# A change to a kernel

A Trainium2 kernel in raw Bass. Each change is traced through the code before it is run; then its result is given, and at the end why.

## The inputs

From the reference program:

~~~python
kernel_name = 'mk_gnn_ffn_d1_gnn_r32_0107b0'
~~~

The reference program's inputs, by name, type and shape:

~~~text
x: float32 [625, 256]
src: int32 [20000]
dst: int32 [20000]
L0_gnn_W0: float32 [512, 256]
L0_gnn_b0: float32 [256]
L0_gnn_W1: float32 [512, 256]
L0_gnn_b1: float32 [256]
L0_gnn_W2: float32 [512, 256]
L0_gnn_b2: float32 [256]
L0_gnn_Wf: float32 [1024, 256]
L0_gnn_bf: float32 [256]
L0_ffn_Wg: float32 [256, 8]
L0_ffn_bg: float32 [8]
L0_ffn_W1: float32 [8, 256, 512]
L0_ffn_b1: float32 [8, 512]
L0_ffn_W2: float32 [8, 512, 256]
L0_ffn_b2: float32 [8, 256]
~~~

## The kernel

This version passes the check below. Parts that the changes do not touch are left out, as marked.

~~~python
import concourse.bass as bass
from concourse import mybir
from contextlib import ExitStack
import numpy as np
NODES = 625
EDGES = 20000
D = 256
LEVELS = 3
EXPERTS = 8
HID = 512
EPS = 1e-5
P = 128
NT = -(-NODES // P)
NPAD = NT * P
LAST = NODES - (NT - 1) * P
KC = D // P
HC = HID // P
EP = 125
ET = EDGES // EP
# ... lines 20 to 31 stand in the diff
SLOT_TILES = MAX_TILES + AHEAD
def build(nc, x, src, dst, W, B, Wf, bf, Wg, bg, W1, b1, W2, b2, out):
    f32, f32r = mybir.dt.float32, mybir.dt.float32r
    bf16, i32, i16, u32 = mybir.dt.bfloat16, mybir.dt.int32, mybir.dt.int16, mybir.dt.uint32
    ALU = mybir.AluOpType
    ACT = mybir.ActivationFunctionType
    AX = mybir.AxisListType
    ds = bass.ds
    ys_dram = nc.dram_tensor("ys_rows", [MAX_TILES * P, D], f32, kind="Internal").ap()
    ctx = ExitStack()
    with ctx:
        def sb(name, shape, dt, scope=ctx):
            return scope.enter_context(nc.sbuf_tensor(name, shape, dt))
        def sem(name):
            return ctx.enter_context(nc.semaphore(name))
# ... lines 47 to 52 left out
        ident = sb("ident", [P, P], f32)
        ones_rowf = sb("ones_rowf", [1, P], f32)
        ones_sq = sb("ones_sq", [P, P], f32r)
# ... lines 56 to 62 left out
        newton = sb("newton", [P, NT], f32)
        iota_lo = sb("iota_lo", [P, P], i16)
        gnn = ExitStack()
# ... lines 66 to 84 stand in the diff
        ys_hi = sb("ys_hi", [P, NT, 2 * D], f32r, gnn)
        ys_lo = sb("ys_lo", [P, NT, 2 * D], f32r, gnn)
# ... lines 87 to 111 stand in the diff
        b2_bc = sb("b2_bc", [P, EXPERTS, D], f32, ffn)
        x2 = sb("x2", [P, NT, D], f32, ffn)
        x2_hi = sb("x2_hi", [P, NT, D], f32r, ffn)
        x2_lo = sb("x2_lo", [P, NT, D], f32r, ffn)
        x2_t = sb("x2_t", [P, KC, NPAD], f32, ffn)
# ... lines 117 to 148 left out
        y_back = sb("y_back", [P, NT, 2, D], f32, ffn)
        ffn.close()
        bank = [ctx.enter_context(nc.psum_tensor(f"bank{i}", [P, 512], f32)) for i in range(2)]
        cnt_ps = ctx.enter_context(nc.psum_tensor("cnt_ps", [P, 1024], f32))
        bank += [cnt_ps[:, 0:512], cnt_ps[:, 512:1024]]
        bank += [ctx.enter_context(nc.psum_tensor("bank4", [P, 512], f32))]
        g_ps = [ctx.enter_context(nc.psum_tensor(f"g_ps{i}", [P, 512], f32)) for i in range(3)]
# ... lines 156 to 161 stand in the diff
        ffn_w_in = sem("ffn_w_in")
        ffn_b_in = sem("ffn_b_in")
        consts = sem("consts")
        x_zeroed = sem("x_zeroed")
        pool_chain = sem("pool_chain")
        w_split = sem("w_split")
        b_split = sem("b_split")
# ... lines 169 to 181 stand in the diff
        xn_t_done = sem("xn_t_done")
# ... lines 183 to 194 stand in the diff
        ys_hi_done = sem("ys_hi_done")
        ys_ready = sem("ys_ready")
        z_done = sem("z_done")
# ... lines 198 to 221 left out
        out_stored = sem("out_stored")
        block = ctx.enter_context(nc.Block())
        x_rows = x[0:(NT - 1) * P, :].rearrange("(t p) d -> p t d", p=P)
# ... lines 225 to 242 stand in the diff
            for i, b in enumerate(B + [bf]):
                sp.dma_start(b_rows[i:i + 1, :], b.unsqueeze(0)).then_inc(small_in, 16)
            for l in range(LEVELS + 1):
                if l:
                    sp.wait_ge(w_split, l)
                if l < LEVELS:
                    sp.dma_start(w_stage[:, 0:2, :, :],
                                 W[l].rearrange("(h k p) d -> p h k d", h=2, k=KC)).then_inc(w_in[l], 16)
                sp.dma_start(w_stage[:, 2, :, :],
                             Wf[l * D:(l + 1) * D, :].rearrange("(k p) d -> p k d", k=KC)).then_inc(w_in[l], 16)
            sp.dma_start(wg_sb[:], Wg.rearrange("(k p) e -> p k e", k=KC)).then_inc(ffn_w_in, 16)
            sp.dma_start(bg_row[:], bg.unsqueeze(0)).then_inc(ffn_w_in, 16)
            for e in range(EXPERTS):
                sp.dma_start(w1_sb[:, e, :, :], W1[e].rearrange("(k p) h -> p k h", k=KC)).then_inc(ffn_w_in, 16)
                sp.dma_start(w2_sb[:, e, :, :], W2[e].rearrange("(k p) d -> p k d", k=HC)).then_inc(ffn_w_in, 16)
# ... lines 258 to 260 left out
            sp.wait_ge(x1_ready, NT)
            for e in range(EXPERTS):
                sp.dma_start(b1_bc[:, e, :], b1[e].partition_broadcast(P)).then_inc(ffn_b_in, 16)
            sp.dma_start(b2_bc[:], b2.rearrange("e d -> (e d)").partition_broadcast(P)
                         .rearrange("p (e d) -> p e d", e=EXPERTS)).then_inc(ffn_b_in, 16)
            sp.wait_ge(route_ready, 1)
            tiles = sp.value_load(owner_i[0:1, SLOT_TILES:SLOT_TILES + 1], min_val=MIN_TILES, max_val=MAX_TILES)
            sp.wait_ge(rows_filled, 16)
            with sp.Fori(0, tiles) as s:
                sp.wait_ge(y_ready, s + 1)
                sp.dma_start(ys_dram[ds(s * P, P), :], y_sb[:, ds(s, 1), :]).then_inc(y_stored, 16)
            for t in range(NT):
                rows = P if t < NT - 1 else LAST
                sp.wait_ge(out_ready, t + 1)
                sp.dma_start(out[t * P:t * P + rows, :], x1_sb[0:rows, t, :]).then_inc(out_stored, 16)
            sp.wait_ge(out_stored, 16 * NT)
        @block.gpsimd
        def _(pool):
            n = [0]
            def chain(ins):
                n[0] += 1
                ins.then_inc(pool_chain, 1)
                pool.wait_ge(pool_chain, n[0])
            pool.memset(x_sb[:, NT - 1, :], 0.0).then_inc(x_zeroed, 1)
            chain(pool.memset(ident[:], 0.0))
            pool.affine_select(out=ident[:], in_=ident[:], compare_op=ALU.not_equal, fill=1.0, base=0,
# ... lines 287 to 308 stand in the diff
            pool.wait_ge(small_in, 16 * (LEVELS + 1))
            chain(pool.tensor_copy(b_hi[:], b_rows[:]))
            pool.tensor_tensor(b_lo[:], b_rows[:], b_hi[:].bitcast(f32), ALU.subtract).then_inc(b_split, 1)
            def split_weights(l):
                r = l % 2
                pool.wait_ge(w_in[l], 32 if l < LEVELS else 16)
                if l >= 2:
# ... lines 316 to 323 stand in the diff
                pool.wait_ge(pool_chain, n[0])
                for i, part in parts:
                    pool.tensor_tensor(w_lo[:, r, :, i * D:(i + 1) * D], part,
                                       w_hi[:, r, :, i * D:(i + 1) * D].bitcast(f32), ALU.subtract)\
                        .then_inc(pool_chain, 1)
# ... lines 329 to 344 stand in the diff
                      allow_small_or_imprecise_dtypes=True).then_inc(ffn_consts, 1)
            pool.iota(node_id[:], pattern=[[P, NT]], base=0, channel_multiplier=1,
                      allow_small_or_imprecise_dtypes=True).then_inc(ffn_consts, 1)
            pool.iota(iota_s[:], pattern=[[1, SLOT_TILES], [0, EXPERTS]], base=0, channel_multiplier=0,
                      allow_small_or_imprecise_dtypes=True).then_inc(ffn_consts, 1)
            pool.memset(zeros_e[:], 0.0).then_inc(ffn_consts, 1)
            pool.iota(iota_slot[:], pattern=[[P, SLOT_TILES], [1, P]], base=0, channel_multiplier=0,
                      allow_small_or_imprecise_dtypes=True).then_inc(ffn_consts, 1)
# ... lines 353 to 355 left out
            pool.sem_inc(rows_stored, 1)
# ... lines 357 to 365 left out
        def _(act):
            act.wait_ge(var_ready, 1)
            act.activation(std[:], var_eps[:], ACT.Sqrt).then_inc(std_ready, 1)
            for i, (h, c) in enumerate(Z_OUT):
                act.wait_ge(ht_f_done, i + 1)
                a, b = HALVES[h]
                act.copy(ht_hi[:, c, a:b], ht_f[:, c, a:b]).then_inc(ht_hi_done, 1)
            def ys_upper(l, t):
# ... lines 374 to 392 stand in the diff
                        ys_upper(l, t)
                for i, (h, c) in enumerate(Z_OUT):
                    act.wait_ge(ht_f_done, 4 * (l + 1) + i + 1)
                    a, b = HALVES[h]
                    act.copy(ht_hi[:, c, a:b], ht_f[:, c, a:b]).then_inc(ht_hi_done, 1)
            act.wait_ge(var_ready, 2)
            act.activation(std[:], var_eps[:], ACT.Sqrt).then_inc(std_ready, 1)
            for i in range(KC * NT):
                pass
            for s in range(2):
                act.wait_ge(gathered, s + 1)
                if s:
                    act.wait_ge(up_done, s)
                act.copy(xt[:], gather_ps()).then_inc(xt_ready, 1)
# ... lines 407 to 410 left out
            tiles = act.value_load(owner_i[0:1, SLOT_TILES:SLOT_TILES + 1], min_val=MIN_TILES, max_val=MAX_TILES)
            with act.Fori(0, tiles) as s:
# ... lines 413 to 416 left out
                act.copy(xt[:], gather_ps()).then_inc(xt_ready, 1)
        @block.vector
        def _(dve):
            n = [0]
            def chain(ins):
                n[0] += 1
                ins.then_inc(vec, 1)
                dve.wait_ge(vec, n[0])
            def layer_norm_stats(tile_of, round_):
# ... lines 426 to 431 left out
                dve.tensor_scalar(var_eps[:], mv[:, :, 1], EPS, None, ALU.add).then_inc(var_ready, 1)
# ... lines 433 to 435 left out
                chain(dve.tensor_tensor(newton[:], newton[:], var_eps[:], ALU.mult))
                chain(dve.tensor_scalar(newton[:], newton[:], -0.5, 1.5, ALU.mult, ALU.add))
                chain(dve.tensor_tensor(rstd[:], rstd[:], newton[:], ALU.mult))
            dve.wait_ge(edges_in, 32)
            dve.tensor_single_scalar(hi_nat[:], src_nat[:], 7, ALU.arith_shift_right).then_inc(vec, 1)
            chain_after = dve.tensor_single_scalar(lo_nat[:], src_nat[:], P - 1, ALU.bitwise_and)
            n[0] += 1
            chain(chain_after)
# ... lines 444 to 486 stand in the diff
                dve.tensor_scalar(xn[:, t, :], x_sb[:, t, :], mv[:, t, 0:1], rstd[:, t:t + 1],
                                  ALU.subtract, ALU.mult).then_inc(xn_ready, 1)
            def ht_lower(i):
                h, c = Z_OUT[i % 4]
                a, b = HALVES[h]
                dve.wait_ge(ht_hi_done, i + 1)
                dve.tensor_tensor(ht_lo[:, c, a:b], ht_f[:, c, a:b], ht_hi[:, c, a:b].bitcast(f32),
                                  ALU.subtract).then_inc(ht_ready, 1)
            def ys_lower(l, t):
                k = l * NT + t
                dve.wait_ge(ys_hi_done, k + 1)
                dve.tensor_tensor(ys_lo[:, t, :], bank[ys_bank(l, t)][:, :], ys_hi[:, t, :].bitcast(f32),
                                  ALU.subtract).then_inc(ys_ready, 1)
            for i, (h, c) in enumerate(Z_OUT):
                dve.wait_ge(xn_t_done, i + 1)
                a, b = HALVES[h]
# ... lines 503 to 537 stand in the diff
                        ys_lower(l, t)
                for i, (h, c) in enumerate(Z_OUT):
                    a, b = HALVES[h]
                    dve.wait_ge(z_done, 4 * l + i + 1)
                    dve.scalar_tensor_tensor(ht_f[:, c, a:b], bank[i][:, 0:b - a], 0.0, rdeg[:, a:b],
                                             ALU.max, ALU.mult).then_inc(ht_f_done, 1)
                    ht_lower(4 * (l + 1) + i)
            dve.wait_ge(g_done, 1)
            for t in range(NT):
                dve.tensor_tensor(x1_sb[:, t, :], g_tile(t), x_sb[:, t, :], ALU.add).then_inc(x1_ready, 1)
            dve.wait_ge(x1_ready, NT)
            layer_norm_stats(lambda t: x1_sb[:, t, :], 2)
            for t in range(NT):
                dve.tensor_scalar(x2[:, t, :], x1_sb[:, t, :], mv[:, t, 0:1], rstd[:, t:t + 1],
                                  ALU.subtract, ALU.mult).then_inc(x2_ready, 1)
# ... lines 553 to 555 left out
            for i in range(NT):
                dve.wait_ge(x2_t_ps, i + 1)
                dve.tensor_copy(x2_t[:, :, i * P:(i + 1) * P],
                                bank[i % 2][:, 0:D].rearrange("p (k s) -> p k s", k=KC)).then_inc(x2_t_ready, 1)
# ... lines 560 to 570 left out
            for k in range(2):
                last = dve.tensor_tensor(pick[:, k, :, :], iota_e[:], best_f[:, :, k:k + 1].broadcast_to((P, NT, EXPERTS)),
# ... lines 573 to 615 left out
            for k in range(2):
                last = dve.tensor_tensor(slot_pick[:, k, :, :], pick[:, k, :, :], slot[:], ALU.mult)
# ... lines 618 to 627 left out
            with dve.Fori(0, tiles) as s:
                dve.wait_ge(t_done, s + 1)
                dve.tensor_copy(h_t[:], bank[2].rearrange("p (k s) -> p k s", k=HC)).then_inc(h_t_ready, 1)
# ... lines 631 to 646 left out
        def _(pe):
            def exact3(out_, lhs, rhs, first, last):
                (lh, ll), (rh, rl) = lhs, rhs
                pe.matmul(out_, lh, rh, start=first, stop=False, skip_group_check=True)
                pe.matmul(out_, lh, rl, start=False, stop=False, skip_group_check=True)
                return pe.matmul(out_, ll, rh, start=False, stop=last, skip_group_check=True)
            pe.wait_ge(consts, 1)
            pe.wait_ge(edge_nat_done, 2)
            for a in range(2):
                for j in range(EH):
# ... lines 657 to 673 stand in the diff
                last.then_inc(xn_t_done, 1)
            def ys_product(l, t):
                r, cols, o = l % 2, slice(t * P, (t + 1) * P), bank[ys_bank(l, t)]
                for k in range(KC):
                    exact3(o[:, :], (ht_hi[:, k, cols], ht_lo[:, k, cols]),
                           (w_hi[:, r, k, 0:2 * D], w_lo[:, r, k, 0:2 * D]), k == 0, False)
                pe.matmul(o[:, D:2 * D], row_pick[:, l, :], b_hi[:], start=False, stop=False,
                          skip_group_check=True)
                pe.matmul(o[:, D:2 * D], row_pick[:, l, :], b_lo[:], start=False, stop=True,
                          skip_group_check=True).then_inc(ys_done, 1)
            def g_product(l, t):
                r, cols = l % 2, slice(t * P, (t + 1) * P)
                for k in range(KC):
                    last = exact3(g_tile(t), (ht_hi[:, k, cols], ht_lo[:, k, cols]),
                                  (w_hi[:, r, k, 2 * D:], w_lo[:, r, k, 2 * D:]), False,
                                  l == LEVELS and k == KC - 1)
                return last
            pe.wait_ge(b_split, 2)
            for t in range(NT):
                pe.matmul(g_tile(t), row_pick[:, LEVELS, :], b_hi[:], start=t % 2 == 0, stop=False,
# ... lines 694 to 738 stand in the diff
                    for t in range(NT):
                        pe.wait_ge(ht_ready, 4 * l + (2 if t < 3 else 4))
# ... lines 741 to 764 stand in the diff
                last = g_product(LEVELS, t)
            last.then_inc(g_done, 1)
# ... lines 767 to 774 left out
            for t in range(NT):
                pe.wait_ge(x2_t_ready, t + 1)
                o = bank[4][:, t * EXPERTS:(t + 1) * EXPERTS]
                for k in range(KC):
                    pe.matmul(o, x2_t[:, k, t * P:(t + 1) * P], wg_sb[:, k, :], start=k == 0, stop=False,
                              skip_group_check=True)
# ... lines 781 to 787 left out
            def gather(s):
                pe.wait_ge(hot_ready, s + 1)
                for k in range(KC):
                    o = bank[0][:, k * P:(k + 1) * P]
                    for t in range(NT):
                        pe.matmul(o, x2_hi[:, t, k * P:(k + 1) * P], hot_slot[:, t, :], start=t == 0, stop=False,
                                  skip_group_check=True)
# ... lines 795 to 841 left out
~~~

## The check

Each version is built for the chip and then run in the instruction-level simulator with its race detector on. The run must end, and the outputs must be finite and agree with the reference within bounds. A version can fail by a data race, a semaphore race, a deadlock, NaN or inf, wrong values, a read of memory that it has not written, or a refusal by the build. The simulator fills memory that was never written with NaN and refuses most reads of bytes that still belong to an earlier tile. The race detector takes semaphore waits and drains, with what follows from them, as order. Queue order serves between TensorE's matmuls and transposes, except in the row-tile case below; on another engine it does not order a compute instruction's write after an earlier compute instruction's read, whatever the distance. It also counts as data races, when nothing orders them, two engines on one PSUM bank and 32-partition quadrant, reads included; two matmuls from different row tiles of one tiling mode into one bank and quadrant; and two Pool instructions in which different Q7 cores both read or both write the same 16 partitions, the cores being counted from each operand's start partition. A wait on an engine's compute instruction covers its earlier compute instructions. Most reads of SBUF or PSUM bytes last written under another tensor's name are refused, padding included.

## Change 1, to the kernel above

~~~diff
--- before.py
+++ after.py
@@ -20,12 +20,17 @@
 EH = 2
 EQ = ET // EH
 assert EP * ET == EDGES and EQ * EH == ET and EQ <= P
-WD = 32
-NW = NPAD // WD
-GROUPS = NT
-WPG = NW // GROUPS
-SHIFT = ET
-RING = 8
+CT = 5
+CHUNKS = ET // CT
+UNROLL = 4
+TURNS = CHUNKS // UNROLL
+WD = 48
+AW = NPAD + WD
+MAX_PASSES = -(-NODES // WD)
+KEY = 1024
+EXACT = 4096
+COVER = EXACT // (CT * EP)
+SEGMENTS = 4
 MAX_TILES = (2 * NODES + EXPERTS * (P - 1)) // P
 MIN_TILES = -(-2 * NODES // P)
 AHEAD = 3
@@ -66,19 +71,15 @@
         w_stage = sb("w_stage", [P, 3, KC, D], f32, gnn)
         w_hi = sb("w_hi", [P, 2, KC, 3 * D], f32r, gnn)
         w_lo = sb("w_lo", [P, 2, KC, 3 * D], f32r, gnn)
-        w_diff = sb("w_diff", [P, KC, D], f32, gnn)
         b_rows = sb("b_rows", [LEVELS + 1, D], f32, gnn)
         b_hi = sb("b_hi", [LEVELS + 1, D], f32r, gnn)
         b_lo = sb("b_lo", [LEVELS + 1, D], f32r, gnn)
         row_pick = sb("row_pick", [LEVELS + 1, LEVELS + 1, P], f32r, gnn)
-        a_f = sb("a_f", [P, NT, P], f32, gnn)
-        a_hi = sb("a_hi", [P, NT, NPAD], f32r, gnn)
-        a_lo = sb("a_lo", [P, NT, NPAD], f32r, gnn)
-        deg = sb("deg", [P, P], f32, gnn)
+        a_f = sb("a_f", [P, NT, AW], f32, gnn)
+        a_hi = sb("a_hi", [P, NT, AW], f32r, gnn)
         rdeg = sb("rdeg", [P, NPAD], f32, gnn)
-        dg_f = sb("dg_f", [P, P], f32, gnn)
+        dg_f = sb("dg_f", [P, NT, P], f32, gnn)
         dg_hi = sb("dg_hi", [P, NT, P], f32r, gnn)
-        dg_lo = sb("dg_lo", [P, NT, P], f32r, gnn)
         ht_f = sb("ht_f", [P, KC, NPAD], f32, gnn)
         ht_hi = sb("ht_hi", [P, KC, NPAD], f32r, gnn)
         ht_lo = sb("ht_lo", [P, KC, NPAD], f32r, gnn)
@@ -87,25 +88,28 @@
         xn = x1_sb
         src_nat = sb("src_nat", [EQ, EH, EP], i32, gnn)
         dst_nat = sb("dst_nat", [EQ, EH, EP], i32, gnn)
+        dst_chunk = sb("dst_chunk", [CHUNKS, CT * EP], i32, gnn)
         hi_nat = sb("hi_nat", [EQ, EH, EP], i32, gnn)
         lo_nat = sb("lo_nat", [EQ, EH, EP], i32, gnn)
         edge_nat = sb("edge_nat", [EQ, 2, EH, EP], f32, gnn)
-        edge_col = sb("edge_col", [EP, 2, ET], f32, gnn)
-        span = sb("span", [EQ, 2, EH], f32, gnn)
-        tile_id = sb("tile_id", [EQ, 2, EH], f32, gnn)
-        win_lo = sb("win_lo", [EQ, EH, NW], f32, gnn)
-        touch_a = sb("touch_a", [EQ, EH, NW], f32, gnn)
-        touch = sb("touch", [EQ, EH, NW], f32, gnn)
-        reach = sb("reach", [EQ, 2, EH, NW], f32, gnn)
-        reach_col = sb("reach_col", [2 * EH * NW, 1], f32, gnn)
-        reach_row = sb("reach_row", [1, 2, EH, NW], f32, gnn)
-        range_row = sb("range_row", [1, 4, NW], f32, gnn)
-        zero_row = sb("zero_row", [1, NW], f32, gnn)
-        range_i = sb("range_i", [1, 3, NW], i32, gnn)
-        iota_key = sb("iota_key", [P, NT, NPAD], i16, gnn)
-        hot_lo = sb("hot_lo", [EP, RING, P], bf16, gnn)
-        hot_key = sb("hot_key", [EP, RING, NT, WD], bf16, gnn)
-        zeros_bf = sb("zeros_bf", [1, NT * WD], bf16, gnn)
+        edge_key = sb("edge_key", [EP, ET], f32, gnn)
+        edge_rel = sb("edge_rel", [EP, 2, ET], f32, gnn)
+        edge_turn = sb("edge_turn", [EP, 2, UNROLL * CT], f32, gnn)
+        span = sb("span", [CHUNKS, 2], f32, gnn)
+        span_diag = sb("span_diag", [CHUNKS, 2, CHUNKS], f32, gnn)
+        span_bc = sb("span_bc", [P, 2, CHUNKS], f32, gnn)
+        width = sb("width", [1, CHUNKS], f32, gnn)
+        widest = sb("widest", [1, 1], f32, gnn)
+        steps = sb("steps", [1, MAX_PASSES], f32, gnn)
+        needed = sb("needed", [1, MAX_PASSES], f32, gnn)
+        covers = sb("covers", [CHUNKS, CHUNKS], f32, gnn)
+        cover_row = sb("cover_row", [1, 2], f32, gnn)
+        meta = sb("meta", [1, 2], f32, gnn)
+        meta_i = sb("meta_i", [1, 2], i32, gnn)
+        base_i = sb("base_i", [1, CHUNKS], i32, gnn)
+        iota_key = sb("iota_key", [P, NT, WD], i16, gnn)
+        hot_lo = sb("hot_lo", [EP, UNROLL * CT, P], bf16, gnn)
+        hot_key = sb("hot_key", [EP, UNROLL * CT, NT, WD], bf16, gnn)
         gnn.close()
         ffn = ExitStack()
         b1_bc = sb("b1_bc", [P, EXPERTS, HID], f32, ffn)
@@ -156,6 +160,7 @@
         def g_tile(t):
             return g_ps[t // 2][:, (t % 2) * D:(t % 2) * D + D]
         edges_in = sem("edges_in")
+        chunks_in = sem("chunks_in")
         x_in = sem("x_in")
         small_in = sem("small_in")
         w_in = [sem(f"w_in{l}") for l in range(LEVELS + 1)]
@@ -169,13 +174,15 @@
         ffn_consts = sem("ffn_consts")
         vec = sem("vec")
         edge_nat_done = sem("edge_nat_done")
-        reach_done = sem("reach_done")
+        span_ready = sem("span_ready")
+        span_ps = sem("span_ps")
+        covers_ready = sem("covers_ready")
+        covers_ps = sem("covers_ps")
         edge_t_done = sem("edge_t_done")
         edge_col_done = sem("edge_col_done")
-        reach_t_done = sem("reach_t_done")
-        reach_col_done = sem("reach_col_done")
-        reach_row_ps = sem("reach_row_ps")
-        ranges_ready = sem("ranges_ready")
+        base_ready = sem("base_ready")
+        a_zeroed = sem("a_zeroed")
+        window_moved = sem("window_moved")
         var_ready = sem("var_ready")
         std_ready = sem("std_ready")
         xn_ready = sem("xn_ready")
@@ -183,12 +190,12 @@
         ht_hi_done = sem("ht_hi_done")
         ht_f_done = sem("ht_f_done")
         ht_ready = sem("ht_ready")
-        pair_ready = sem("pair_ready")
-        pair_free = sem("pair_free")
-        window_done = sem("window_done")
-        window_free = sem("window_free")
-        a_hi_done = sem("a_hi_done")
-        a_lo_done = sem("a_lo_done")
+        turn_ready = sem("turn_ready")
+        hot_chunk = sem("hot_chunk")
+        chunk_free = sem("chunk_free")
+        chunk_done = sem("chunk_done")
+        a_written = sem("a_written")
+        a_complete = sem("a_complete")
         cnt_done = sem("cnt_done")
         dg_done = sem("dg_done")
         ys_done = sem("ys_done")
@@ -225,18 +232,19 @@
         HALVES = [(0, 3 * P), (3 * P, NPAD)]
         Z_OUT = [(h, c) for h in range(2) for c in range(KC)]
         def ys_bank(l, t):
-            return 4 if l == 0 or t % 2 == 0 else 0
+            return (4, 2, 3)[t % 3] if l == 0 else (4, 0)[t % 2]
+        SEG_TILES = [[0, 1], [2, 3], [4], []]
         def gather_ps():
             return bank[0][:, 0:D].rearrange("p (k s) -> p k s", k=KC)
-        def load_range(eng, w):
-            first = eng.value_load(range_i[0:1, 0, ds(w, 1)], min_val=0, max_val=ET - 1)
-            end = eng.value_load(range_i[0:1, 1, ds(w, 1)], min_val=1, max_val=ET)
-            shift = eng.value_load(range_i[0:1, 2, ds(w, 1)], min_val=1, max_val=SHIFT + NW * ET)
-            return first, end, shift
+        def passes(eng):
+            return eng.value_load(meta_i[0:1, 0:1], min_val=1, max_val=MAX_PASSES)
+        def window_start(eng, c):
+            return eng.value_load(base_i[0:1, ds(c, 1)], min_val=0, max_val=NPAD)
         @block.sync
         def _(sp):
             sp.dma_start(dst_nat[:], dst.rearrange("(j q e) -> q j e", j=EH, e=EP)).then_inc(edges_in, 16)
             sp.dma_start(src_nat[:], src.rearrange("(j q e) -> q j e", j=EH, e=EP)).then_inc(edges_in, 16)
+            sp.dma_start(dst_chunk[:], dst.rearrange("(c e) -> c e", c=CHUNKS)).then_inc(chunks_in, 16)
             sp.wait_ge(x_zeroed, 1)
             sp.dma_start(x_sb[:, 0:NT - 1, :], x_rows).then_inc(x_in, 16)
             sp.dma_start(x_sb[0:LAST, NT - 1, :], x[(NT - 1) * P:NODES, :]).then_inc(x_in, 16)
@@ -287,22 +295,18 @@
                                pattern=[[-1, P]], channel_multiplier=1).then_inc(consts, 1)
             pool.iota(iota_lo[:], pattern=[[1, P]], base=0, channel_multiplier=0,
                       allow_small_or_imprecise_dtypes=True).then_inc(consts, 1)
-            pool.iota(win_lo[:], pattern=[[0, EH], [WD, NW]], base=0, channel_multiplier=0,
+            pool.iota(iota_key[:], pattern=[[KEY, NT], [1, WD]], base=0, channel_multiplier=0,
                       allow_small_or_imprecise_dtypes=True).then_inc(consts, 1)
-            pool.iota(tile_id[:, 0, :], pattern=[[EQ, EH]], base=1, channel_multiplier=1,
+            pool.iota(steps[:], pattern=[[WD, MAX_PASSES]], base=0, channel_multiplier=0,
                       allow_small_or_imprecise_dtypes=True).then_inc(consts, 1)
-            pool.iota(tile_id[:, 1, :], pattern=[[-EQ, EH]], base=ET, channel_multiplier=-1,
-                      allow_small_or_imprecise_dtypes=True).then_inc(consts, 1)
-            pool.iota(iota_key[:], pattern=[[NPAD, NT], [1, NPAD]], base=0, channel_multiplier=0,
-                      allow_small_or_imprecise_dtypes=True).then_inc(consts, 1)
-            pool.memset(zeros_bf[:], 0.0).then_inc(consts, 1)
-            pool.memset(zero_row[:], 0.0).then_inc(consts, 1)
             pool.memset(ones_rowf[:], 1.0).then_inc(consts, 1)
             pool.memset(ones_sq[:].bitcast(f32), 1.0).then_inc(consts, 1)
             pool.memset(ones_bf[:], 1.0).then_inc(consts, 1)
             chain(pool.memset(tri_bf[:], 0.0))
             pool.affine_select(out=tri_bf[:], in_=tri_bf[:], compare_op=ALU.is_ge, fill=1.0, base=0,
                                pattern=[[-1, P]], channel_multiplier=1).then_inc(consts, 1)
+            pool.memset(a_f[:], 0.0).then_inc(a_zeroed, 1)
+            pool.memset(a_hi[:].bitcast(f32), 0.0).then_inc(a_zeroed, 1)
             pool.wait_ge(consts, 1)
             pool.tensor_copy(row_pick[:], ident[0:LEVELS + 1, 0:LEVELS + 1].unsqueeze(2)
                              .broadcast_to((LEVELS + 1, LEVELS + 1, P))).then_inc(b_split, 1)
@@ -316,8 +320,8 @@
                     pool.wait_ge(z_done if l - 2 < LEVELS else g_done, 4 * (l - 1))
                 parts = [(2, w_stage[:, 2, :, :])]
                 if l < LEVELS:
-                    chain(pool.tensor_tensor(w_diff[:], w_stage[:, 0, :, :], w_stage[:, 1, :, :], ALU.subtract))
-                    parts = [(0, w_stage[:, 1, :, :]), (1, w_diff[:]), (2, w_stage[:, 2, :, :])]
+                    chain(pool.tensor_tensor(w_stage[:, 0, :, :], w_stage[:, 0, :, :], w_stage[:, 1, :, :], ALU.subtract))
+                    parts = [(0, w_stage[:, 1, :, :]), (1, w_stage[:, 0, :, :]), (2, w_stage[:, 2, :, :])]
                 for i, part in parts:
                     pool.tensor_copy(w_hi[:, r, :, i * D:(i + 1) * D], part).then_inc(pool_chain, 1)
                     n[0] += 1
@@ -329,16 +333,7 @@
                     n[0] += 1
                 pool.wait_ge(pool_chain, n[0])
                 pool.sem_inc(w_split, 1)
-            def split_group(g):
-                pool.wait_ge(a_hi_done, WPG * (g + 1))
-                pool.tensor_tensor(a_lo[:, :, g * P:(g + 1) * P], a_f[:],
-                                   a_hi[:, :, g * P:(g + 1) * P].bitcast(f32), ALU.subtract).then_inc(a_lo_done, 1)
-            split_weights(0)
-            for g in range(GROUPS):
-                split_group(g)
-                if g == 0:
-                    split_weights(1)
-            for l in range(2, LEVELS + 1):
+            for l in range(LEVELS + 1):
                 split_weights(l)
             pool.wait_ge(x1_ready, NT)
             pool.iota(iota_e[:], pattern=[[0, NT], [1, EXPERTS]], base=0, channel_multiplier=0,
@@ -374,19 +369,29 @@
                 n = l * NT + t
                 act.wait_ge(ys_done, n + 1)
                 act.copy(ys_hi[:, t, :], bank[ys_bank(l, t)][:, :]).then_inc(ys_hi_done, 1)
-            act.sem_inc(window_free, 2)
-            for g in range(GROUPS):
-                if g >= 1:
-                    act.wait_ge(a_lo_done, g)
-                with act.Fori(0, WPG // 2) as i:
-                    for half in range(2):
-                        act.wait_ge(window_done, i * 2 + (g * WPG + half + 1))
-                        pane = bank[half][:, 0:NT * WD].rearrange("p (n w) -> p n w", n=NT)
-                        act.copy(a_f[:, :, ds(i * (2 * WD) + half * WD, WD)], pane)
-                        act.copy(a_hi[:, :, ds(i * (2 * WD) + (g * P + half * WD), WD)], pane)\
-                            .then_inc(a_hi_done, 1)
-                        act.drain().then_inc(window_free, 1)
-                ys_upper(0, g)
+            def write_turn(turn, g):
+                for c in range(UNROLL):
+                    pane = bank[c % 2][:, 0:NT * WD].rearrange("p (n w) -> p n w", n=NT)
+                    start = window_start(act, g * UNROLL + c)
+                    act.wait_ge(chunk_done, turn * UNROLL + (c + 1))
+                    act.copy(a_f[:, :, ds(start, WD)], pane).then_inc(a_written, 1)
+                    act.copy(a_hi[:, :, ds(start, WD)], pane)
+            act.wait_ge(a_zeroed, 2)
+            act.wait_ge(base_ready, 1)
+            act.sem_inc(a_written, 1)
+            for i in range(SEGMENTS):
+                with act.Fori(i * TURNS // SEGMENTS, (i + 1) * TURNS // SEGMENTS) as g:
+                    write_turn(g, g)
+                if i:
+                    for t in SEG_TILES[i - 1]:
+                        ys_upper(0, t)
+            n_passes = passes(act)
+            with act.If(n_passes > 1):
+                with act.Fori(1, n_passes) as v:
+                    act.wait_ge(base_ready, v + 1)
+                    with act.Fori(0, TURNS) as g:
+                        write_turn(v * TURNS + g, g)
+            act.drain().then_inc(a_complete, 1)
             for l in range(LEVELS):
                 if l:
                     for t in range(NT):
@@ -444,43 +449,37 @@
             dve.tensor_copy(edge_nat[:, 0, :, :], lo_nat[:]).then_inc(edge_nat_done, 1)
             dve.scalar_tensor_tensor(edge_nat[:, 1, :, :], hi_nat[:], float(NPAD), dst_nat[:], ALU.mult, ALU.add)\
                 .then_inc(edge_nat_done, 1)
-            dve.wait_ge(consts, 6)
-            for j in range(EH):
-                dve.tensor_reduce(span[:, 0, j:j + 1], dst_nat[:, j, :], AX.X, ALU.min)
-                last = dve.tensor_reduce(span[:, 1, j:j + 1], dst_nat[:, j, :], AX.X, ALU.max)
-            chain(last)
-            for j in range(EH):
-                last = dve.tensor_scalar(touch_a[:, j, :], win_lo[:, j, :], span[:, 1, j:j + 1], None, ALU.is_le)
-            chain(last)
-            for j in range(EH):
-                dve.tensor_scalar(touch[:, j, :], win_lo[:, j, :], float(WD), span[:, 0, j:j + 1],
-                                  ALU.add, ALU.is_gt).then_inc(vec, 1)
-                n[0] += 1
-            dve.wait_ge(vec, n[0])
-            chain(dve.tensor_tensor(touch[:], touch[:], touch_a[:], ALU.mult))
-            for k in range(2):
-                for j in range(EH):
-                    dve.tensor_scalar(reach[:, k, j, :], touch[:, j, :], tile_id[:, k, j:j + 1], None, ALU.mult)\
-                        .then_inc(reach_done, 1)
+            dve.wait_ge(chunks_in, 16)
+            dve.tensor_reduce(span[:, 0:1], dst_chunk[:], AX.X, ALU.min)
+            chain(dve.tensor_reduce(span[:, 1:2], dst_chunk[:], AX.X, ALU.max))
+            dve.wait_ge(consts, 1)
+            for i in range(2):
+                dve.tensor_scalar(span_diag[:, i, :], ident[0:CHUNKS, 0:CHUNKS], span[:, i:i + 1], None, ALU.mult)\
+                    .then_inc(span_ready, 1)
             dve.wait_ge(edge_t_done, 1)
-            dve.tensor_copy(edge_col[:], bank[0][0:EP, 0:2 * ET].rearrange("p (a t) -> p a t", a=2)).then_inc(edge_col_done, 1)
-            dve.wait_ge(reach_t_done, 1)
-            dve.tensor_reduce(reach_col[:], bank[1][0:2 * EH * NW, 0:EQ], AX.X, ALU.max).then_inc(reach_col_done, 1)
-            dve.wait_ge(reach_row_ps, 1)
-            chain(dve.tensor_copy(reach_row[:], bank[4][0:1, 0:2 * EH * NW]
-                                  .rearrange("p (k j w) -> p k j w", k=2, j=EH)))
-            first, end, shift, count = (range_row[:, i, :] for i in range(4))
-            chain(dve.tensor_tensor(end, reach_row[:, 0, 0, :], reach_row[:, 0, 1, :], ALU.max))
-            chain(dve.tensor_tensor(first, reach_row[:, 1, 0, :], reach_row[:, 1, 1, :], ALU.max))
-            chain(dve.tensor_scalar(first, first, -1.0, float(ET), ALU.mult, ALU.add))
-            chain(dve.tensor_scalar(first, first, float(ET - 1), None, ALU.min))
-            chain(dve.scalar_tensor_tensor(end, first, 1.0, end, ALU.add, ALU.max))
-            chain(dve.tensor_tensor(count, end, first, ALU.subtract))
-            dve.wait_ge(consts, 8)
-            chain(dve.tensor_tensor_scan(shift, count, zero_row[:], 0.0, ALU.add, ALU.add))
-            chain(dve.tensor_tensor(shift, shift, end, ALU.subtract))
-            chain(dve.tensor_scalar(shift, shift, float(SHIFT), None, ALU.add))
-            dve.tensor_copy(range_i[:], range_row[:, 0:3, :]).then_inc(ranges_ready, 1)
+            cols = bank[0][0:EP, 0:2 * ET].rearrange("p (a t) -> p a t", a=2)
+            dve.tensor_copy(edge_rel[:, 0, :], cols[:, 0, :]).then_inc(edge_col_done, 1)
+            dve.tensor_copy(edge_key[:], cols[:, 1, :]).then_inc(edge_col_done, 1)
+            dve.wait_ge(span_ps, 1)
+            chain(dve.tensor_copy(span_bc[:], bank[1][:, 0:2 * CHUNKS].rearrange("p (a c) -> p a c", a=2)))
+            def set_windows():
+                dve.tensor_tensor(edge_rel[:, 1, :].rearrange("p (c i) -> p c i", i=CT),
+                                  edge_key[:].rearrange("p (c i) -> p c i", i=CT),
+                                  span_bc[0:EP, 0, :].unsqueeze(2).broadcast_to((EP, CHUNKS, CT)), ALU.subtract)
+                dve.tensor_copy(base_i[:], span_bc[0:1, 0, :]).then_inc(base_ready, 1)
+            chain(dve.tensor_tensor(width[:], span_bc[0:1, 1, :], span_bc[0:1, 0, :], ALU.subtract))
+            chain(dve.tensor_reduce(widest[:], width[:], AX.X, ALU.max))
+            dve.wait_ge(consts, 4)
+            chain(dve.tensor_scalar(needed[:], steps[:], widest[:], None, ALU.is_le))
+            chain(dve.tensor_reduce(meta[:, 0:1], needed[:], AX.X, ALU.add))
+            chain(dve.tensor_scalar(covers[:], span_bc[0:CHUNKS, 0, :], span[:, 1:2], None, ALU.is_le))
+            dve.scalar_tensor_tensor(covers[:], span_bc[0:CHUNKS, 0, :], span[:, 0:1], covers[:],
+                                     ALU.is_ge, ALU.mult).then_inc(covers_ready, 1)
+            dve.wait_ge(covers_ps, 1)
+            chain(dve.tensor_reduce(cover_row[:, 0:1], bank[1][0:1, 128:128 + CHUNKS], AX.X, ALU.max))
+            chain(dve.tensor_scalar(meta[:, 1:2], cover_row[:, 0:1], float(COVER), None, ALU.is_gt))
+            chain(dve.tensor_copy(meta_i[:], meta[:]))
+            set_windows()
             dve.wait_ge(x_in, 32)
             layer_norm_stats(lambda t: x_sb[:, t, :], 1)
             for t in range(NT):
@@ -503,35 +502,45 @@
                 dve.tensor_copy(ht_f[:, c, a:b], bank[i][:, 0:b - a]).then_inc(ht_f_done, 1)
             for i in range(4):
                 ht_lower(i)
-            def degree(g):
-                cols = slice(g * P, (g + 1) * P)
-                dve.wait_ge(cnt_done, g + 1)
-                dve.tensor_scalar(deg[:], cnt_ps[:, cols], 1.0, None, ALU.max).then_inc(vec, 1)
-                dve.tensor_tensor(dg_f[:], cnt_ps[:, cols], ident[:], ALU.mult).then_inc(vec, 1)
-                n[0] += 2
-                dve.wait_ge(vec, n[0])
-                dve.reciprocal(rdeg[:, cols], deg[:]).then_inc(vec, 1)
-                n[0] += 1
-                chain(dve.tensor_copy(dg_hi[:, g, :], dg_f[:]))
-                chain(dve.tensor_tensor(dg_lo[:, g, :], dg_f[:], dg_hi[:, g, :].bitcast(f32), ALU.subtract))
-                dve.sem_inc(dg_done, 1)
-            dve.wait_ge(ranges_ready, 1)
-            dve.wait_ge(edge_col_done, 1)
-            for g in range(GROUPS):
-                with dve.Fori(g * WPG, (g + 1) * WPG) as w:
-                    first_t, end_t, shift_t = load_range(dve, w)
-                    with dve.Fori(first_t, end_t) as t:
-                        pair = dve.snap(shift_t + t)
-                        place = dve.snap(pair & (RING - 1))
-                        dve.wait_ge(pair_free, pair)
-                        dve.tensor_scalar(hot_lo[:, ds(place, 1), :], iota_lo[0:EP, :], edge_col[:, 0, ds(t, 1)],
-                                          None, ALU.is_equal)
-                        dve.tensor_scalar(hot_key[:, ds(place, 1), :, :], iota_key[0:EP, :, ds(w * WD, WD)],
-                                          edge_col[:, 1, ds(t, 1)], None, ALU.is_equal).then_inc(pair_ready, 1)
-                ys_lower(0, g)
-                if g:
-                    degree(g - 1)
-            degree(GROUPS - 1)
+            def hot_turn(turn, g):
+                dve.tensor_copy(edge_turn[:], edge_rel[:, :, ds(g * (UNROLL * CT), UNROLL * CT)])\
+                    .then_inc(turn_ready, 1)
+                dve.wait_ge(turn_ready, turn + 1)
+                for c in range(UNROLL):
+                    dve.wait_ge(chunk_free, turn * UNROLL + (c + 1))
+                    for i in range(c * CT, (c + 1) * CT):
+                        dve.tensor_scalar(hot_lo[:, i, :], iota_lo[0:EP, :], edge_turn[:, 0, i:i + 1], None,
+                                          ALU.is_equal)
+                        last = dve.tensor_scalar(hot_key[:, i, :, :], iota_key[0:EP], edge_turn[:, 1, i:i + 1],
+                                                 None, ALU.is_equal)
+                    last.then_inc(hot_chunk, 1)
+            dve.wait_ge(base_ready, 1)
+            dve.wait_ge(edge_col_done, 2)
+            for i in range(SEGMENTS):
+                with dve.Fori(i * TURNS // SEGMENTS, (i + 1) * TURNS // SEGMENTS) as g:
+                    hot_turn(g, g)
+                if i:
+                    for t in SEG_TILES[i - 1]:
+                        ys_lower(0, t)
+            n_passes = passes(dve)
+            with dve.If(n_passes > 1):
+                with dve.Fori(1, n_passes) as v:
+                    dve.wait_ge(a_written, v * CHUNKS + 1)
+                    dve.tensor_scalar(span_bc[:, 0, :], span_bc[:, 0, :], float(WD), float(NPAD),
+                                      ALU.add, ALU.min).then_inc(window_moved, 1)
+                    dve.wait_ge(window_moved, v)
+                    set_windows()
+                    dve.wait_ge(base_ready, v + 1)
+                    with dve.Fori(0, TURNS) as g:
+                        hot_turn(v * TURNS + g, g)
+            dve.wait_ge(cnt_done, 1)
+            cnt = cnt_ps[:, 0:NPAD]
+            dve.tensor_tensor(dg_f[:], cnt.rearrange("p (t m) -> p t m", t=NT),
+                              ident[:].unsqueeze(1).broadcast_to((P, NT, P)), ALU.mult).then_inc(dg_done, 1)
+            dve.tensor_scalar(rdeg[:], cnt, 1.0, None, ALU.max).then_inc(dg_done, 1)
+            dve.wait_ge(dg_done, 2)
+            dve.tensor_copy(dg_hi[:], dg_f[:]).then_inc(dg_done, 1)
+            chain(dve.reciprocal(rdeg[:], rdeg[:]))
             for l in range(LEVELS):
                 if l:
                     for t in range(NT):
@@ -657,17 +666,20 @@
                     o = a * ET + j * EQ
                     last = pe.transpose(bank[0][0:EP, o:o + EQ], edge_nat[:, a, j, :], ident[0:EQ, 0:EQ])
             last.then_inc(edge_t_done, 1)
-            pe.wait_ge(reach_done, 2 * EH)
-            pe.transpose(bank[1][0:2 * EH * NW, 0:EQ], reach[:].rearrange("q k j w -> q (k j w)"),
-                         ident[0:EQ, 0:EQ]).then_inc(reach_t_done, 1)
-            pe.wait_ge(reach_col_done, 1)
-            pe.transpose(bank[4][0:1, 0:2 * EH * NW], reach_col[:], ident[0:2 * EH * NW, 0:2 * EH * NW])\
-                .then_inc(reach_row_ps, 1)
+            pe.wait_ge(consts, 6)
+            pe.wait_ge(span_ready, 2)
+            pe.matmul(bank[1][:, 0:2 * CHUNKS], ones_sq[0:CHUNKS, :].bitcast(f32),
+                      span_diag[:].rearrange("q a c -> q (a c)"), start=True, stop=True).then_inc(span_ps, 1)
+            pe.wait_ge(covers_ready, 1)
+            pe.matmul(bank[1][:, 128:128 + CHUNKS], ones_sq[0:CHUNKS, :].bitcast(f32), covers[:],
+                      start=True, stop=True).then_inc(covers_ps, 1)
             pe.wait_ge(edge_t_done, 1)
             for i, (h, c) in enumerate(Z_OUT):
                 a, b = HALVES[h]
                 if i == 0:
-                    pe.wait_ge(edge_col_done, 1)
+                    pe.wait_ge(edge_col_done, 2)
+                if i == 1:
+                    pe.wait_ge(base_ready, 1)
                 for t in range(a // P, b // P):
                     pe.wait_ge(xn_ready, t + 1)
                     last = pe.transpose(bank[i][:, t * P - a:(t + 1) * P - a], xn[:, t, c * P:(c + 1) * P], ident[:])
@@ -694,45 +706,53 @@
                           skip_group_check=True)
                 pe.matmul(g_tile(t), row_pick[:, LEVELS, :], b_lo[:], start=False, stop=False,
                           skip_group_check=True)
-            pe.wait_ge(consts, 12)
-            pe.wait_ge(ranges_ready, 1)
+            def sum_turn(turn, g):
+                for c in range(UNROLL):
+                    pane = bank[c % 2][:, 0:NT * WD]
+                    start = window_start(pe, g * UNROLL + c)
+                    pe.wait_ge(hot_chunk, turn * UNROLL + (c + 1))
+                    for i in range(c * CT, (c + 1) * CT):
+                        last = pe.matmul(pane, hot_lo[:, i, :], hot_key[:, i, :, :].rearrange("p n w -> p (n w)"),
+                                         start=i == c * CT, stop=False, skip_group_check=True)
+                    last.then_inc(chunk_free, 1)
+                    pe.wait_ge(a_written, turn * UNROLL + (c + 1))
+                    pe.matmul(pane, ident[:], a_f[:, :, ds(start, WD)], start=False, stop=True,
+                              skip_group_check=True).then_inc(chunk_done, 1)
+            pe.wait_ge(consts, 8)
+            pe.wait_ge(base_ready, 1)
+            pe.wait_ge(a_zeroed, 2)
             pe.wait_ge(ht_f_done, 4)
-            pe.sem_inc(pair_free, SHIFT + RING - 1)
-            pe.sem_inc(pair_ready, SHIFT - 1)
-            for g in range(GROUPS):
-                with pe.Fori(g * (WPG // 2), (g + 1) * (WPG // 2)) as w2:
-                    for half in range(2):
-                        w = w2 * 2 + half
-                        pane = bank[half][:, 0:NT * WD]
-                        first_t, end_t, shift_t = load_range(pe, w)
-                        pe.wait_ge(window_free, w + 1)
-                        pe.matmul(pane, zeros_bf[:, 0:P], zeros_bf[:], start=True, stop=False, skip_group_check=True)
-                        with pe.Fori(first_t, end_t) as t:
-                            pair = pe.snap(shift_t + t)
-                            place = pe.snap(pair & (RING - 1))
-                            pe.wait_ge(pair_ready, pair)
-                            pe.matmul(pane, hot_lo[:, ds(place, 1), :].rearrange("p a m -> p (a m)"),
-                                      hot_key[:, ds(place, 1), :, :].rearrange("p a n w -> p (a n w)"),
-                                      start=False, stop=False, skip_group_check=True).then_inc(pair_free, 1)
-                        pe.matmul(pane, zeros_bf[:, 0:P], zeros_bf[:], start=False, stop=True,
-                                  skip_group_check=True).then_inc(window_done, 1)
-                if g == 0:
+            pe.sem_inc(chunk_free, UNROLL)
+            for i in range(SEGMENTS):
+                with pe.Fori(i * TURNS // SEGMENTS, (i + 1) * TURNS // SEGMENTS) as g:
+                    sum_turn(g, g)
+                if i == 0:
                     pe.wait_ge(w_split, 1)
                     pe.wait_ge(ht_ready, 4)
-                if g:
-                    pe.wait_ge(ys_ready, g)
-                ys_product(0, g)
-                g_product(0, g)
-                cols = slice(g * P, (g + 1) * P)
-                pe.wait_ge(a_lo_done, g + 1)
-                if g:
-                    pe.wait_ge(dg_done, g)
-                for u in range(NT):
-                    pe.matmul(cnt_ps[:, cols], ones_sq[:], a_hi[:, u, cols], start=u == 0, stop=False,
-                              skip_group_check=True)
-                    last = pe.matmul(cnt_ps[:, cols], ones_sq[:], a_lo[:, u, cols], start=False,
-                                     stop=u == NT - 1, skip_group_check=True)
+                for t in SEG_TILES[i]:
+                    if t >= 3:
+                        pe.wait_ge(ys_ready, t - 2)
+                    ys_product(0, t)
+            n_passes = passes(pe)
+            with pe.If(n_passes > 1):
+                with pe.Fori(1, n_passes) as v:
+                    pe.wait_ge(base_ready, v + 1)
+                    with pe.Fori(0, TURNS) as g:
+                        sum_turn(v * TURNS + g, g)
+            large = pe.value_load(meta_i[0:1, 1:2], min_val=0, max_val=1)
+            pe.wait_ge(a_complete, 1)
+            pe.wait_ge(ys_ready, NT)
+            parts = [slice(0, 512), slice(512, NPAD)]
+            def degrees(ones, a_t):
+                for cols in parts:
+                    for u in range(NT):
+                        last = pe.matmul(cnt_ps[:, cols], ones, a_t[:, u, cols], start=u == 0, stop=u == NT - 1,
+                                         skip_group_check=True)
                 last.then_inc(cnt_done, 1)
+            with pe.If(large > 0):
+                degrees(ones_sq[:].bitcast(f32), a_f)
+            with pe.Else():
+                degrees(ones_sq[:], a_hi)
             for l in range(LEVELS):
                 if l:
                     pe.wait_ge(w_split, l + 1)
@@ -741,24 +761,32 @@
                         if t >= 2:
                             pe.wait_ge(ys_ready, l * NT + t - 1)
                         ys_product(l, t)
-                    for t in range(NT):
-                        g_product(l, t)
-                if l == 0:
-                    pe.wait_ge(dg_done, GROUPS)
-                for i, (h, c) in enumerate(Z_OUT):
-                    a, b = HALVES[h]
-                    o = bank[i]
-                    m = slice(c * P, (c + 1) * P)
-                    ms = slice(D + c * P, D + (c + 1) * P)
-                    for u in range(NT):
-                        if i == 0:
-                            pe.wait_ge(ys_ready, l * NT + (u + 1 if l == 0 else max(u + 1, NT - 1)))
-                        exact3(o[:, 0:b - a], (ys_hi[:, u, m], ys_lo[:, u, m]),
-                               (a_hi[:, u, a:b], a_lo[:, u, a:b]), u == 0, False)
-                    for j in range(a // P, b // P):
-                        last = exact3(o[:, j * P - a:(j + 1) * P - a], (ys_hi[:, j, ms], ys_lo[:, j, ms]),
-                                      (dg_hi[:, j, :], dg_lo[:, j, :]), False, j == b // P - 1)
-                    last.then_inc(z_done, 1)
+                for t in range(NT):
+                    g_product(l, t)
+                def z_sums(y_parts, a_t, dg_t):
+                    for i, (h, c) in enumerate(Z_OUT):
+                        a, b = HALVES[h]
+                        o = bank[i]
+                        m = slice(c * P, (c + 1) * P)
+                        ms = slice(D + c * P, D + (c + 1) * P)
+                        for u in range(NT):
+                            if i == 0:
+                                pe.wait_ge(ys_ready, l * NT + (u + 1 if l == 0 else max(u + 1, NT - 1)))
+                            for y in y_parts:
+                                pe.matmul(o[:, 0:b - a], y[:, u, m], a_t[:, u, a:b], start=u == 0 and y is y_parts[0],
+                                          stop=False, skip_group_check=True)
+                        if l == 0 and i == 0:
+                            pe.wait_ge(dg_done, 3)
+                        for j in range(a // P, b // P):
+                            for y in y_parts:
+                                last = pe.matmul(o[:, j * P - a:(j + 1) * P - a], y[:, j, ms], dg_t[:, j, :],
+                                                 start=False, stop=j == b // P - 1 and y is y_parts[-1],
+                                                 skip_group_check=True)
+                        last.then_inc(z_done, 1)
+                with pe.If(large > 0):
+                    z_sums([ys_hi[:].bitcast(f32), ys_lo[:].bitcast(f32)], a_f, dg_f)
+                with pe.Else():
+                    z_sums([ys_hi, ys_lo], a_hi, dg_hi)
             pe.wait_ge(w_split, LEVELS + 1)
             for t in range(NT):
                 pe.wait_ge(ht_ready, 4 * LEVELS + (2 if t < 3 else 4))
~~~

### Trace

1. The hunks in order.
 - Constants: CT=5, CHUNKS=160/5=32, UNROLL=4, TURNS=8, WD=48, AW=688, MAX_PASSES=14, KEY=1024, COVER=4096//625=6, SEGMENTS=4.
 - Buffers: `w_diff`, `a_lo`, `deg`, `dg_lo`, the reach buffers and the ring go. `a_f`/`a_hi` become [P,5,688]. `dst_chunk`, `edge_key`, `edge_rel`, `edge_turn`, `span*`, `covers`, `meta_i`, `base_i` and 20-place hot buffers come.
 - Semaphores: the pair, window and reach semaphores give way to `turn_ready`, `hot_chunk`, `chunk_free`, `chunk_done`, `a_written`, `a_complete` and others.
 - Helpers: `ys_bank` rotates 4,2,3 at layer 0, and `window_start` loads from `base_i`.
 - SP loads `dst_chunk`.
 - Pool: new iotas, zeroed A, `w_stage` half 0 rewritten in place, no `split_group`.
 - ACT: `write_turn`.
 - DVE: spans, windows, `hot_turn`, one degree pass.
 - PE: span and cover products, `sum_turn`, two branches for degrees and for Z.

2. Space. Per partition, `a_lo` frees 12800 bytes, `iota_key` drops from 6400 to 480, `w_diff` frees 2048 and `dg_lo` 2560. Growth is `a_f` 13760−2560, `a_hi` 13760−12800, `hot_key` 9600−2560, `hot_lo` 5120−2048, `dg_f` +2048, `dst_chunk` +2500 and `edge_rel`/`edge_key`/`edge_turn` about 2 KiB. The removed buffers also include `edge_col`, `reach` and the row buffers. Growth beyond the frees is a few KiB at most, and a total cannot be formed from the printed lines. No refusal is shown.

3. Counts of `consts`. ident 1, iota_lo 2, iota_key 3, steps 4, ones_rowf 5, ones_sq 6, ones_bf 7, tri_bf 8. DVE waits for 4 before `steps`. PE waits for 6 before `ones_sq`, then 8. These agree. Both A memsets precede any A access, through `a_zeroed` 2.

4. Start-up banks. PE transposes edges into bank 0 and DVE copies them out with `edge_col_done` 1 and 2. PE waits for 2 before `xn` transposes reuse bank 0. Bank 1 gets the span product, then covers after `covers_ready`. DVE's last read of it precedes `base_ready`, and PE waits `base_ready` 1 at i==1. `pe.wait_ge(ht_f_done, 4)` clears banks 0 to 3 before the sums. Start-up is ordered.

5. Window bounds. `base_i` is at most 640, and 640+48=688=AW. Chunk 31 uses hot places 15..19, and each place is rewritten one turn later. `chunk_free` starts at 4. Turn 1 chunk 0 waits for 5, which is PE's chunk 0. The hot buffers are safe.

6. Progress. ACT adds 1 to `a_written`, so PE's chunk 0 waits for 1, then raises `chunk_done` to 1. ACT copies and makes `a_written` 2, and chunk 1 waits for 2. At chunk 31 PE waits for 32, and ACT leaves 33. Pass v=1 has DVE waiting for 1·32+1=33. No cycle appears here. Segments of 2 turns leave PE, ACT and DVE in agreement on layer-0 tiles.

7. Is the pane free when PE starts a new chunk? ACT does `act.copy(a_f[:, :, ds(start, WD)], pane).then_inc(a_written, 1)` and then `act.copy(a_hi[:, :, ds(start, WD)], pane)` with no increment. Both read `bank[c % 2]`.
 - Chunk 0: PE fills bank 0 and `chunk_done` is 1. ACT's a_f copy makes `a_written` 2, and its a_hi copy is still to read bank 0.
 - Chunk 1: PE works in bank 1 and waits `a_written` 2, which is met by the a_f copy of chunk 0. It then issues the ident matmul.
 - Chunk 2: PE waits only `hot_chunk` 3, then writes bank 0 with `start=True`. Its next `a_written` wait, for 3, comes after these five matmuls.

8. Could another path cover chunk 0's a_hi copy? `hot_chunk` comes from DVE, whose waits are on `chunk_free`, a PE increment. DVE learns nothing of ACT within a pass. A wait on an ACT instruction covers earlier ones, but a_hi is later than the a_f copy whose increment PE saw. The increment that would cover it is chunk 1's a_f copy (`a_written` 3). The removed code had `act.drain().then_inc(window_free, 1)` and `pe.wait_ge(window_free, w + 1)` for this, and both are gone. In the middle, chunk 17 against chunk 15's a_hi copy in bank 1 has the same gap, as does chunk 31 against chunk 29's. The Trainium skill, "PSUM — Partial Sum Buffer", asks that a TensorE write and a ScalarE read of one bank and quadrant be kept apart by a semaphore. This is a data race on every turn, whatever the data.

9. `edge_turn` on DVE. Turn 0 ends with `tensor_scalar` reads of `edge_turn[:, 1, 19:20]`, then `last.then_inc(hot_chunk, 1)`. Turn 1 starts with `dve.tensor_copy(edge_turn[:], ...)`, and its `turn_ready` wait comes only after that copy. DVE waits on no increment of its last reads first. Under the check, queue order does not place this DVE write after the earlier reads. This is a second unordered pair.

10. Key values. Does `edge_key` agree with `iota_key`? The iota is `pattern=[[KEY, NT], [1, WD]]`, giving 1024·h+j with j<48. The edge line is unchanged: `hi_nat[:], float(NPAD), dst_nat[:]`, giving 640·h+dst. After the base is subtracted, an edge of source tile 1 at offset 3 is 643, while the iota offers 1024..1071 for that tile. Tile 2 gives 1283 against 2048 and up. Only source tile 0 matches for in-window edges, so most of A would be missing. The result stays finite, since degrees are clamped to at least 1, but it is wrong.

11. Remaining places. `base_i` is rewritten only after `a_written` reaches v·32+1, which follows every engine's loads of that pass. `a_complete` comes from a drain, so the final A reads are ordered. In the degree pass, `dg_done` 2 precedes the `dg_hi` copy and the in-place reciprocal. The in-place `w_stage` difference is chained, and the next load waits on `w_split`. The f32 views have their own `a_f` and `dg_f` data.

12. Weighing. The pane race exists from chunk 2 on every schedule, and the `edge_turn` race from turn 1. Both are met inside the sums, long before outputs can be compared. The key mismatch would give wrong values on its own, but only at the end. The forecast is a data race reported first, most likely on PSUM bank 0 between ACT's `a_hi` copy and PE's next pane.

Verdict before the run: it fails with a data race (chance of passing: 3 in 100).

### Result

The version failed with a data race.

~~~text
RaceCondition: Single-core race (core 0)
WRITE(edge_turn) without proper synchronization with prior op READ(edge_turn) which is DVE instruction #53, but this WRITE is only synchronized with DVE instructions through #52.
Prior Instruction I-1045 : DVE TensorScalarPtr wait:S[chunk_free]>=R[DVE_tmp_1042] out=[dt.bfloat16@hot_lo_set:[[2560, 125], [1, 128]]] in=[dt.int16@iota_lo_set:[[128, 125], [1, 128]], dt.float32@edge_turn_set:[[40, 125], [1, 1]]] op0=AluOpType.is_equal reverse0=False op1=AluOpType.bypass reverse1=False apply_transpose=False is_tensor_scalar_addr=False is_scalar_tensor_tensor=False is_tensor_tensor_scan=False negate_second_output=False 
Current Instruction I-1030 : DVE TensorCopy out=[dt.float32@edge_turn_set:[[40, 125], [1, 40]]] in=[dt.float32@edge_rel_set:R[DVE_tmp_1035][[320, 125], [160, 2], [1, 20]]]  update:S[turn_ready]++1
~~~

## Trying a fix

Step 9 found this: I-1030 is the `edge_turn` copy, I-1045 (DVE #53) a `hot_lo` read, and DVE order is known only through #52. The copy needs a wait on `hot_chunk` at `turn * UNROLL`. Steps 7 and 10 name two further faults, mended too.

~~~diff
--- before.py
+++ after.py
@@ -375,6 +375,6 @@
                     start = window_start(act, g * UNROLL + c)
                     act.wait_ge(chunk_done, turn * UNROLL + (c + 1))
+                    act.copy(a_hi[:, :, ds(start, WD)], pane)
                     act.copy(a_f[:, :, ds(start, WD)], pane).then_inc(a_written, 1)
-                    act.copy(a_hi[:, :, ds(start, WD)], pane)
             act.wait_ge(a_zeroed, 2)
             act.wait_ge(base_ready, 1)
@@ -448,5 +448,5 @@
             chain(chain_after)
             dve.tensor_copy(edge_nat[:, 0, :, :], lo_nat[:]).then_inc(edge_nat_done, 1)
-            dve.scalar_tensor_tensor(edge_nat[:, 1, :, :], hi_nat[:], float(NPAD), dst_nat[:], ALU.mult, ALU.add)\
+            dve.scalar_tensor_tensor(edge_nat[:, 1, :, :], hi_nat[:], float(KEY), dst_nat[:], ALU.mult, ALU.add)\
                 .then_inc(edge_nat_done, 1)
             dve.wait_ge(chunks_in, 16)
@@ -504,4 +504,5 @@
                 ht_lower(i)
             def hot_turn(turn, g):
+                dve.wait_ge(hot_chunk, turn * UNROLL)
                 dve.tensor_copy(edge_turn[:], edge_rel[:, :, ds(g * (UNROLL * CT), UNROLL * CT)])\
                     .then_inc(turn_ready, 1)
~~~

Each turn adds exactly 4 to `hot_chunk`, so the wait covers every earlier read of `edge_turn` and is 0 at turn 0; it cannot block. With `a_hi` copied first, `a_written` covers both reads of the pane before its reuse. Keys of 1024 per source tile match `iota_key`, and offsets below 640 reach no neighbouring tile. No count or buffer changes. The remaining risk is a fault in the degree or Z branches that the race hid. Chance of passing: 79 in 100.

The patched version passed the check.

The run confirms the three edits together, none alone; the patched version was not run on a chip. The `hot_chunk` wait adds real order and cures the reported fault. "it cannot block" holds only of a deadlock: the counts come from DVE's own earlier compares, but from turn 1 on the copy can be held until the last turn's compares are done. The swap makes `a_written`, and so PE's next `ident` product, wait for both copies. "a `hot_lo` read" is false: I-1045 has `out=[dt.bfloat16@hot_lo_set`, and reads `edge_turn`.

## Why change 1 failed

The check decides: outside TensorE, queue order does not put a compute instruction's write after an earlier compute instruction's read. Before the change no refill existed: the compares read `edge_col`, which the sums never rewrote.

For a chip this pair is unclear. The Trainium skill, "VectorE: DVE Perf Modes", measures stale same-engine read-after-write and says that an instruction not held starts earlier. Those measurements are of reads after writes, so they are no evidence either way for this write after a read.

The trace in hindsight. The forecast of a data race was right, and step 9 found the reported pair.

Step 8 is false in "DVE learns nothing of ACT within a pass": `ys_lower` waits on `ys_hi_done` between segments. Its claim that chunk 17 against chunk 15's `a_hi` copy "has the same gap" is false too. Chunk 15 ends segment 1, `ys_upper(0, 0)` follows it on ACT, and DVE waits for that before it raises `hot_chunk` to 17 and 18. Chunks 2 and 31 keep the gap.

Step 12's "most likely on PSUM bank 0" is false: the message names `edge_turn`.

The pane race and step 10's key mismatch were not run on their own. The patched version has neither: it copies `a_hi` before the `a_f` copy that raises `a_written`, and uses `float(KEY)`.

To carry over. When a loop refills a small staging buffer on the engine that reads it, check that a wait or a drain, directly or by way of another engine, puts the refill after the previous trip's last read. A wait on the refill itself does not put the refill after the previous trip's last read.
